# A change to a kernel

A Trainium2 kernel in raw Bass. Each change is traced through the code before it is run; then its result is given, and at the end why.

## The inputs

From the reference program:

~~~python
kernel_name = 'mk_cond_resid_d1_seqx_r4_ac04f9'
~~~

The reference program's inputs, by name, type and shape:

~~~text
x: float32 [32, 64, 1024]
cond_512: float32 [32, 128]
L0_cond_weights: float32 [4, 64, 64, 3]
L0_cond_biases: float32 [4, 64]
L0_cond_mod_w: float32 [4, 64, 128]
L0_cond_mod_b: float32 [4, 64]
~~~

## The kernel

This version passes the check below. Parts that the changes do not touch are left out, as marked.

~~~python
from contextlib import ExitStack
import concourse.bass as bass
from concourse import mybir
F32 = mybir.dt.float32
ACT = mybir.ActivationFunctionType
ALU = mybir.AluOpType
AX_X = mybir.AxisListType.X
# ... lines 8 to 15 stand in the diff
    STYLE = cond.shape[1]
    PAIRS = B // 2
    SCALE2 = 1.0 / (C * K * K)
    SCALE = float(SCALE2 ** 0.5)
    EPS = 1e-8
    BP = B + 2
    NR, NF, NH = 3, 5, 7
    EDGE = 3
    XW = L + 6
    NO, NE = 258, 259
    NM = 255
    BASE = 508
    NX, NO_T, NW = 4, 4, 3
    ctx = ExitStack()
    with ctx:
        def sb(name, shape, dt=F32):
            return ctx.enter_context(nc.sbuf_tensor(name, shape, dt))
        def ps(name, shape):
            return ctx.enter_context(nc.psum_tensor(name, shape, F32))
        def sem(name):
            return ctx.enter_context(nc.semaphore(name))
        def bufs(make, name, n, *a):
            return [make(f"{name}{s}", *a) for s in range(n)]
        ident = sb("ident", [P, P])
# ... lines 40 to 55 stand in the diff
        da = sb("da", [P, LAYERS, B])
# ... lines 57 to 70 stand in the diff
        o_st = sb("o_st", [P, 3, C])
        xe = sb("xe", [C, 2, B, 8])
        xse = sb("xse", [C, 2, B, 8])
        x0e = sb("x0e", [P, 2, B, 7])
        ye = sb("ye", [P, 2, B, 6])
        ze = sb("ze", [P, 2, B, 5])
        yc = sb("yc", [P, B])
        zc = sb("zc", [P, B])
        oc = sb("oc", [P, B])
        oe = sb("oe", [C, B, 2, EDGE])
# ... lines 81 to 87 stand in the diff
        t_sb = bufs(sb, "t_sb", 2, [P, 2, NM])
        r_sb = bufs(sb, "r_sb", 2, [P, 2, 2, NM])
        ot = bufs(sb, "ot", NO_T, [P, L])
        p_m2 = ps("p_m2", [P, 2, 512])
        p_m13 = ps("p_m13", [P, 2, 2, 256])
        p_lo = ps("p_lo", [P, 2, 512])
        p_le = ps("p_le", [P, 2, 512])
        p_R, p_H, p_Ho = p_lo, p_le[:, 0], p_le[:, 1]
        padded = sem("padded")
        zeroed = sem("zeroed")
        ident_made = sem("ident_made")
        w_loaded = sem("w_loaded")
        mw_loaded = sem("mw_loaded")
        cond_loaded = sem("cond_loaded")
        mb_loaded = sem("mb_loaded")
# ... lines 103 to 115 stand in the diff
        sqrt_done = sem("sqrt_done")
        w0s_made = sem("w0s_made")
        lo_done = sem("lo_done")
        le_done = sem("le_done")
        uo_made = sem("uo_made")
        ud_made = sem("ud_made")
        A_made = sem("A_made")
        R_done = sem("R_done")
        R_evac = sem("R_evac")
        H_done = sem("H_done")
        H_evac = sem("H_evac")
# ... lines 127 to 132 stand in the diff
        r_made = sem("r_made")
        out_made = sem("out_made")
        edge_put = sem("edge_put")
        stored = bufs(sem, "stored", NO_T)
# ... lines 137 to 142 stand in the diff
            return pvec[:, v, p:p + 1]
        block = ctx.enter_context(nc.Block())
        @block.gpsimd
        def _(pool):
            pool.memset(ident[:], 0.0).then_inc(zeroed, 1)
# ... lines 148 to 181 stand in the diff
                ends = ot[p % NO_T][:]
                ends = bass.AP(ends.tensor, ends.offset, [list(ends.ap[0]), [L - EDGE, 2], [1, EDGE]])
                pool.tensor_copy(ends, oep[:, p]).then_inc(edge_put, 1)
# ... lines 185 to 194 stand in the diff
                sp.dma_start(xin[p % NX][:, 1:1 + L], x[2 * p:2 * p + 2].rearrange("a c l -> (a c) l"))\
                    .then_inc(x_loaded[p % NX], 16)
            def place_H(p):
                w = Hw[p % NW]
                sp.wait_ge(H_sums, p + 1)
                sp.wait_ge(H_evac, p + 1)
                sp.dma_start(w[C:P, 1], w[0:C, 0]).then_inc(H_placed[p % NW], 16)
                sp.dma_start(w[0:C, 1], w[C:P, 0]).then_inc(H_placed[p % NW], 16)
            def store(p):
                sp.wait_ge(out_made, 2 * (p + 1))
                sp.wait_ge(edge_put, p + 1)
# ... lines 206 to 219 stand in the diff
                    load(p + 4)
                if p + 2 < PAIRS:
                    place_H(p + 2)
                store(p)
            for s in range(NO_T):
# ... lines 225 to 273 stand in the diff
                    for s in range(2):
                        rows = slice(s * C, (s + 1) * C)
                        for h in range(2):
                            i0 = h * BASE + first + k
                            ins = pe.matmul(bank[h * C:(h + 1) * C, s, 0:n], w0s[p % 2][rows, k, :],
                                            xin[p % NX][rows, i0:i0 + 2 * n - 1:2], start=(k == 0),
                                            stop=(k == K - 1), skip_group_check=True)
                ins.then_inc(done, 1)
# ... lines 282 to 307 stand in the diff
            def compose_H(p):
# ... lines 309 to 315 stand in the diff
                                        R_sb[s][0:C, 0:NR].rearrange("p a c -> p (a c)"), start=(c == 0),
                                        stop=(c == NF - 1), skip_group_check=True)
                        if c < NF - 1:
                            pe.matmul(p_Ho[s * C:(s + 1) * C, (c + 1) * C:(c + NR) * C], F_st[C:P, c, :],
                                      R_sb[s][C:P, 0:NR - 1].rearrange("p a c -> p (a c)"), start=(c == 0),
                                      stop=(c == NF - 2), skip_group_check=True)
                ins.then_inc(H_done, 1)
            def tap(p, h, s, blk):
                return Hw[p % NW][h * C:(h + 1) * C, 0 if h == s else 1, blk, :]
            def product(p, bank, j, blocks):
                for k, blk in enumerate(blocks):
# ... lines 327 to 381 stand in the diff
                for h in range(2):
# ... lines 383 to 394 stand in the diff
                                        xse[:, side, :, k:k + 6], start=(k == 0), stop=(k == K - 1),
                                        skip_group_check=True)
                ins.then_inc(put["x0e"], 1)
            def edge_y():
                pe.wait_ge(made["x0e"], 1)
                pe.wait_ge(made["y_st"], 1)
# ... lines 401 to 404 left out
                ins.then_inc(put["ye"], 1)
            def edge_z():
                pe.wait_ge(made["ye"], 1)
# ... lines 408 to 410 left out
                ins.then_inc(put["ze"], 1)
            def edge_out():
                pe.wait_ge(made["ze"], 1)
                for k in range(3):
                    for side in range(2):
                        ins = pe.matmul(p_e[side * C:(side + 1) * C, 0:B * EDGE], o_st[:, k, :],
# ... lines 417 to 467 stand in the diff
            def make_A(p):
                wait(act, R_done, p)
                act.activation(A_sb[:, 0:K], G_mv[:], ACT.Copy, scale=pcol(W_E2, p)).then_inc(A_made, 1)
            def evac_R(p):
                act.wait_ge(R_done, p + 1)
                wait(act, H_done, p)
                for s in range(2):
                    act.activation(R_sb[s][:], p_R[:, s, 0:NR * C].rearrange("p (a c) -> p a c", c=C),
                                   ACT.Copy, scale=col(V_E1, p * 2 + s)).then_inc(R_evac, 1)
# ... lines 477 to 491 stand in the diff
                act.activation(t_sb[p % 2][:], p_m2[:, :, 0:NM], ACT.Identity, scale=pcol(W_D3, p), bias=pcol(W_C, p))\
                   .then_inc(t_made, 1)
# ... lines 494 to 532 stand in the diff
                    evac_odd(p + 1)
                if p + 2 < PAIRS:
                    scale_w0(p + 2)
                if p == 0:
                    act.wait_ge(made["c"], 2)
# ... lines 538 to 545 left out
        def _(dve):
            n_step = [0]
            last = [None]
            def step(ins, name=None):
                if name:
                    ins.then_inc(made[name], 1)
# ... lines 552 to 556 left out
            def then():
                dve.wait_ge(*last[0])
            def tt(o, a, b, op, name=None):
                step(dve.tensor_tensor(o, a, b, op), name)
            def ts(o, a, s1, s2=None, op0=ALU.mult, op1=ALU.bypass, name=None):
                if s2 is None:
                    step(dve.tensor_scalar(o, a, s1, None, op0), name)
                else:
                    step(dve.tensor_scalar(o, a, s1, s2, op0, op1), name)
            def stt(o, a, s1, b, op0, op1, name=None):
                step(dve.scalar_tensor_tensor(out=o, in0=a, scalar=s1, in1=b, op0=op0, op1=op1), name)
            for b in range(NX):
                dve.memset(xin[b][:, 0:1], 0.0)
# ... lines 570 to 608 stand in the diff
                dve.wait_ge(t_made, p + 1)
                wait(dve, out_made, 2 * (p - 1))
                xs = xin[p % NX][:, EDGE + 1:]
                xs = bass.AP(xs.tensor, xs.offset, [list(xs.ap[0]), [BASE, 2], [2, NM], [1, 2]])
                dve.tensor_tensor(r_sb[p % 2][:].rearrange("p h a m -> p h m a"), xs,
                                  t_sb[p % 2][:].unsqueeze(3).to_broadcast([P, 2, NM, 2]), ALU.add).then_inc(r_made, 1)
            def finish(p):
                dve.wait_ge(m13_done, p + 1)
                dve.wait_ge(r_made, p + 1)
                wait(dve, stored[p % NO_T], 16 * (p // NO_T))
                for h in range(2):
                    n0 = EDGE + h * BASE
                    o = ot[p % NO_T][:, n0 + 2 * h:n0 + 2 * NM].rearrange("p (m a) -> p a m", a=2)
                    dve.scalar_tensor_tensor(out=o, in0=p_m13[:, h, :, h:NM], scalar=pcol(W_D3, p),
# ... lines 623 to 677 stand in the diff
                    tt(d[side], src(side, width), bc(scale, rows, width), ALU.mult)
                then()
                for side in range(2):
                    stt(d[side], bc(offset, rows, width), times, d[side], ALU.mult, ALU.add,
                        name if side and name else None)
            def one_after_the_other(side, width):
# ... lines 684 to 686 left out
            def edge_x0():
                dve.wait_ge(put["x0e"], 1)
                edge(x0e[0:C], one_below_the_other, lo, 6, V_A0, V_B0, None)
                then()
                ts(x0e[C:P, :, :, 0:6], x0e[0:C, :, :, 1:7], 1.0, name="x0e")
            def edge_y():
                dve.wait_ge(put["ye"], 1)
# ... lines 694 to 697 left out
            def edge_z():
                dve.wait_ge(put["ze"], 1)
                edge(ze, one_after_the_other, all_, 4, V_E2, V_SB2, "ze")
            def edge_out():
                dve.wait_ge(put["oe"], 1)
                for op in range(3):
                    for side in range(2):
                        d = oe[:, :, side, :]
                        if op == 0:
                            tt(d, one_below_the_other(side, EDGE), bc(V_D3, lo, EDGE), ALU.mult)
                        elif op == 1:
                            ts(d, d, bias[0:C, 3:4], op0=ALU.add)
                        else:
                            first = 4 if side else 1
                            tt(d, d, xe[:, side, :, first:first + EDGE], ALU.add, "oe" if side else None)
# ... lines 713 to 731 stand in the diff
    import numpy as _np
    import concourse.bacc as _bacc
    from concourse import mybir as _mybir
# ... lines 735 to 746 left out
~~~

## The check

Each version is built for the chip and then run in the instruction-level simulator with its race detector on. The run must end, and the outputs must be finite and agree with the reference within bounds. A version can fail by a data race, a semaphore race, a deadlock, NaN or inf, wrong values, a read of memory that it has not written, or a refusal by the build. The simulator fills memory that was never written with NaN and refuses most reads of bytes that still belong to an earlier tile.

## Change 1, to the kernel above

~~~diff
--- before.py
+++ after.py
@@ -8,8 +8,8 @@
 P = 128
 BLUR = (1, 3, 3, 1)
 BLURS = (1, 6, 15, 20, 15, 6, 1)
-V_S0, V_A0, V_B0, V_E1, V_E2, V_D3, V_SB1, V_SB2, NVEC = range(9)
-W_S0, W_D3, W_C, W_E2, NPV = range(5)
+V_A0, V_B0, V_E1, V_E2, V_D3, V_SB1, V_SB2, NVEC = range(8)
+W_S0, W_D3, W_C, W_E2, W_A0, NPV = range(6)
 def modulated_conv_kernel(nc, x, cond, weights, biases, mod_w, mod_b, out):
     B, C, L = x.shape
     LAYERS, _, _, K = weights.shape
@@ -40,16 +40,15 @@
         wn = sb("wn", [C, LAYERS, C, K])
         mwn = sb("mwn", [P, 2, STYLE])
         cn = sb("cn", [B, STYLE])
-        bn = sb("bn", [LAYERS, 2, C])
         biases2 = sb("biases2", [P, 2, LAYERS])
         mbias, bias = biases2[:, 0], biases2[:, 1]
-        mwT = sb("mwT", [P, LAYERS, 2, C])
+        mwT = sb("mwT", [P, LAYERS, C])
         cT = sb("cT", [P, B])
         style = sb("style", [P, LAYERS, B])
         style2 = sb("style2", [P, LAYERS, B])
         wsq = sb("wsq", [C, LAYERS, C, K])
         wsum = sb("wsum", [C, LAYERS, C])
-        wsumT = sb("wsumT", [C, LAYERS, 2, C])
+        wsumT = sb("wsumT", [P, LAYERS, C])
         dt_ = sb("dt_", [P, LAYERS, B])
         dq = sb("dq", [P, LAYERS, B])
         dr = sb("dr", [P, LAYERS, B])
@@ -57,14 +56,15 @@
         dm = sb("dm", [P, LAYERS, B])
         vec = sb("vec", [P, NVEC, BP])
         pvec = sb("pvec", [P, NPV, PAIRS])
-        coef = sb("coef", [C, len(BLURS) + len(BLUR), 1])
-        prod = sb("prod", [C, K, len(BLURS), C])
-        blur1 = sb("blur1", [C, 2 * NF, C])
-        blur = sb("blur", [C, 2, 6, C])
+        cid2 = sb("cid2", [C, 12, C])
+        cid1 = sb("cid1", [C, 8, C])
+        coef = sb("coef", [C, len(BLUR), 1])
+        prod = sb("prod", [C, K, len(BLUR), C])
         F_st = sb("F_st", [P, NF, C])
         V_st = sb("V_st", [P, K, C])
         G_mv = sb("G_mv", [P, K, C])
         w0T = sb("w0T", [P, K, C])
+        w2T = sb("w2T", [P, K, C])
         sqrt_warm = sb("sqrt_warm", [P, 1])
         y_st = sb("y_st", [P, 6, C])
         z_st = sb("z_st", [P, 3, P])
@@ -81,7 +81,7 @@
         oep = sb("oep", [P, PAIRS, 2, EDGE])
         xin = bufs(sb, "xin", NX, [P, XW])
         w0s = bufs(sb, "w0s", 2, [P, K, C])
-        u = [bufs(sb, f"u{s}_", 2, [P, 3, 260]) for s in range(2)]
+        u = bufs(sb, "u", 2, [P, 2, 3, 260])
         A_sb = sb("A_sb", [P, K + 1, C])
         R_sb = bufs(sb, "R_sb", 2, [P, NR, C])
         Hw = bufs(sb, "Hw", NW, [P, 2, NH + 3, C])
@@ -103,13 +103,12 @@
         b_loaded = sem("b_loaded")
         e_loaded = sem("e_loaded")
         x_loaded = bufs(sem, "x_loaded", NX)
-        put = {n: sem(f"put_{n}") for n in ("styleT", "w0T", "w2T", "wsumT", "mbias", "bias", "style", "demod",
+        put = {n: sem(f"put_{n}") for n in ("styleT", "w0T", "w2T", "wsumT", "style", "demod",
                                             "GT", "FT", "oT", "x0e", "ye", "ze", "oe", "yc", "zc", "oc")}
         coef_made = sem("coef_made")
         blur_step = sem("blur_step")
-        blurred = {n: sem(f"blurred_{n}") for n in ("1_twice", "3", "1")}
         copied = {n: sem(f"copied_{n}") for n in ("styleT", "wsumT", "w0T", "G_mv", "V_st", "F_st", "w2T", "o_st")}
-        made = {n: sem(f"made_{n}") for n in ("wsum", "style2", "dt", "s0", "bias", "vec", "y_st", "D3",
+        made = {n: sem(f"made_{n}") for n in ("cid", "wsum", "style2", "dt", "s0", "e2", "e1", "a0", "vec", "y_st", "z_st",
                                               "zc", "xse", "x0e", "ye", "ze", "yc", "c", "oe", "oep")}
         dve_step = sem("dve_step")
         act_step = sem("act_step")
@@ -127,6 +126,7 @@
         H_added = sem("H_added")
         H_sums = sem("H_sums")
         H_placed = bufs(sem, "H_placed", NW)
+        H_crossed = sem("H_crossed")
         m2_done = sem("m2_done")
         m13_done = sem("m13_done")
         t_made = sem("t_made")
@@ -137,6 +137,8 @@
         def wait(eng, s, value):
             if value > 0:
                 eng.wait_ge(s, value)
+        def placed(p):
+            return p // NW + (p % NW > 0)
         def col(v, n):
             return vec[:, v, n:n + 1]
         def pcol(v, p):
@@ -148,34 +150,34 @@
             pool.wait_ge(zeroed, 1)
             pool.affine_select(out=ident[:], in_=ident[:], compare_op=ALU.not_equal, fill=1.0, base=0,
                                pattern=[[-1, P]], channel_multiplier=1).then_inc(ident_made, 1)
-            for j, v in enumerate(BLURS + BLUR):
-                pool.memset(coef[:, j], float(v)).then_inc(coef_made, 1)
-            for t in (blur1, blur, z_st, xe, x0e, ye, ze):
+            for t in (cid2, cid1, z_st, xe, x0e, ye, ze, y_st):
                 pool.memset(t[:], 0.0).then_inc(zeroed, 1)
-            pool.wait_ge(zeroed, 8)
+            for j, v in enumerate(BLUR):
+                pool.memset(coef[:, j], v / 4).then_inc(coef_made, 1)
+            pool.wait_ge(made["s0"], 1)
+            pool.wait_ge(e_loaded, 32)
+            for side in range(2):
+                pool.tensor_tensor(xse[:, side], xe[:, side],
+                                   style[0:C, 0, :].unsqueeze(2).to_broadcast([C, B, 8]), ALU.mult)\
+                    .then_inc(made["xse"], 1)
+            pool.wait_ge(zeroed, 9)
+            pool.wait_ge(copied["w2T"], 1)
+            for dst, src in ((z_st[C:P, 0, 0:C], w2T[C:P, 0]), (z_st[0:C, 1, 0:C], w2T[0:C, 1]),
+                             (z_st[0:C, 1, C:P], w2T[0:C, 0]), (z_st[C:P, 1, 0:C], w2T[C:P, 2]),
+                             (z_st[C:P, 1, C:P], w2T[C:P, 1]), (z_st[0:C, 2, C:P], w2T[0:C, 2])):
+                pool.tensor_copy(dst, src).then_inc(made["z_st"], 1)
+            pool.wait_ge(t_made, 1)
             pool.wait_ge(w_loaded, 16)
-            pool.wait_ge(coef_made, len(BLURS + BLUR))
-            n_step = 0
-            for dst, layer, j0, n, name in ((blur1[:], 1, 0, len(BLURS), "1_twice"),
-                                            (blur[:, 1], 3, len(BLURS), len(BLUR), "3"),
-                                            (blur[:, 0], 1, len(BLURS), len(BLUR), "1")):
-                for k in range(K):
-                    pool.tensor_tensor(prod[:, k, 0:n], wn[:, layer, :, k].unsqueeze(1).to_broadcast([C, n, C]),
-                                       coef[:, j0:j0 + n].to_broadcast([C, n, C]), ALU.mult).then_inc(blur_step, 1)
-                    n_step += 1
-                for k in range(K):
-                    pool.wait_ge(blur_step, n_step)
-                    pool.tensor_tensor(dst[:, k:k + n], dst[:, k:k + n], prod[:, k, 0:n], ALU.add)\
-                        .then_inc(blurred[name] if k == K - 1 else blur_step, 1)
-                    n_step += k < K - 1
-                pool.wait_ge(blurred[name], 1)
-                if name == "1_twice":
-                    pool.wait_ge(made["s0"], 1)
-                    pool.wait_ge(e_loaded, 32)
-                    for side in range(2):
-                        pool.tensor_tensor(xse[:, side], xe[:, side],
-                                           vec[0:C, V_S0, 0:B].unsqueeze(2).to_broadcast([C, B, 8]), ALU.mult)\
-                            .then_inc(made["xse"], 1)
+            pool.wait_ge(coef_made, len(BLUR))
+            n = len(BLUR)
+            for k in range(K):
+                pool.tensor_tensor(prod[:, k], wn[:, 1, :, k].unsqueeze(1).to_broadcast([C, n, C]),
+                                   coef[:].to_broadcast([C, n, C]), ALU.mult).then_inc(blur_step, 1)
+            for k in range(K):
+                pool.wait_ge(blur_step, K + k)
+                pool.tensor_tensor(y_st[0:C, k:k + n], y_st[0:C, k:k + n], prod[:, k], ALU.add).then_inc(blur_step, 1)
+            pool.wait_ge(blur_step, 2 * K)
+            pool.tensor_copy(y_st[C:P, 4:6], y_st[0:C, 2:4]).then_inc(made["y_st"], 1)
             pool.wait_ge(made["oep"], 2)
             for p in range(PAIRS):
                 wait(pool, stored[p % NO_T], 16 * (p // NO_T))
@@ -185,10 +187,6 @@
         @block.sync
         def _(sp):
             sp.dma_start(wn[:], weights.rearrange("l o i k -> o l i k")).then_inc(w_loaded, 16)
-            sp.dma_start(mwn[:], mod_w.rearrange("(t l) c s -> (l c) t s", t=2)).then_inc(mw_loaded, 16)
-            sp.dma_start(cn[:], cond).then_inc(cond_loaded, 16)
-            sp.dma_start(bn[:, 0, :], mod_b).then_inc(mb_loaded, 16)
-            sp.dma_start(bn[:, 1, :], biases).then_inc(b_loaded, 16)
             def load(p):
                 wait(sp, le_done, p - NX + 1)
                 wait(sp, r_made, p - NX + 1)
@@ -206,14 +204,11 @@
                 sp.dma_start(out[2 * p:2 * p + 2].rearrange("a c l -> (a c) l"), ot[p % NO_T][:])\
                     .then_inc(stored[p % NO_T], 16)
             sp.wait_ge(padded, NX)
-            load(0)
-            load(1)
+            for p in range(4):
+                load(p)
             sp.wait_ge(zeroed, 5)
             sp.dma_start(xe[:, 0, :, 1:8], x[:, :, 0:7].rearrange("b c n -> c b n")).then_inc(e_loaded, 16)
             sp.dma_start(xe[:, 1, :, 0:7], x[:, :, L - 7:L].rearrange("b c n -> c b n")).then_inc(e_loaded, 16)
-            load(2)
-            load(3)
-            place_H(0)
             place_H(1)
             for p in range(PAIRS):
                 if p + 4 < PAIRS:
@@ -225,49 +220,56 @@
                 sp.wait_ge(stored[s], 16 * (PAIRS // NO_T))
         @block.tensor
         def _(pe):
-            def taps_transposed(l, c0):
+            def taps_transposed(l, bank, c0):
                 for k in range(K):
                     for h in range(2):
-                        ins = pe.matmul(p_m13[h * C:(h + 1) * C, 0, c0 // 256, c0 % 256 + k * C:c0 % 256 + (k + 1) * C],
+                        ins = pe.matmul(bank[h * C:(h + 1) * C, c0 + k * C:c0 + (k + 1) * C],
                                         wn[:, l, :, k], ident[0:C, 0:C], start=True, stop=True)
                 return ins
-            def biases_down(j, bank):
-                for h in range(2):
-                    ins = pe.matmul(bank[h * C:(h + 1) * C, 0:LAYERS], bn[:, j, :], ident[0:LAYERS, 0:LAYERS],
-                                    start=True, stop=True)
+            def blurred_taps(l, bank, cid, n):
+                for k in range(K):
+                    for h in range(2):
+                        b0 = 2 + h - k
+                        ins = pe.matmul(bank[h * C:(h + 1) * C, 0:n * C], wn[:, l, :, k],
+                                        cid[:, b0:b0 + 2 * n - 1:2, :], start=(k == 0), stop=(k == K - 1),
+                                        skip_group_check=True)
                 return ins
+            b_m13 = [p_m13[:, h].rearrange("p a n -> p (a n)") for h in range(2)]
             pe.wait_ge(ident_made, 1)
-            pe.wait_ge(w_loaded, 16)
-            taps_transposed(0, 0).then_inc(put["w0T"], 1)
             pe.wait_ge(mw_loaded, 16)
             pe.wait_ge(cond_loaded, 16)
+            pe.transpose(p_m2[:, 0, 2 * P:2 * P + B], cn[:], ident[0:B, 0:B])
             for t in range(2):
-                pe.transpose(p_m2[:, 0, t * P:(t + 1) * P], mwn[:, t, :], ident[:])
-            pe.transpose(p_m2[:, 0, 2 * P:2 * P + B], cn[:], ident[0:B, 0:B]).then_inc(put["styleT"], 1)
-            pe.wait_ge(mb_loaded, 16)
-            biases_down(0, p_le[:, 0]).then_inc(put["mbias"], 1)
-            pe.wait_ge(b_loaded, 16)
-            biases_down(1, p_le[:, 1]).then_inc(put["bias"], 1)
+                ins = pe.transpose(p_m2[:, 0, t * P:(t + 1) * P], mwn[:, t, :], ident[:])
+            ins.then_inc(put["styleT"], 1)
+            pe.wait_ge(w_loaded, 16)
+            taps_transposed(0, b_m13[0], 0).then_inc(put["w0T"], 1)
+            pe.wait_ge(copied["styleT"], 1)
+            for l in range(LAYERS):
+                for h in range(2):
+                    ins = pe.matmul(p_m2[h * C:(h + 1) * C, 1, l * B:(l + 1) * B], mwT[:, l], cT[:],
+                                    start=True, stop=True, skip_group_check=True)
+            ins.then_inc(put["style"], 1)
+            for a in range(K):
+                for h in range(2):
+                    ins = pe.matmul(b_m13[1][h * C:(h + 1) * C, a * C:(a + 1) * C], wn[:, 3, :, K - 1 - a],
+                                    ident[0:C, 0:C], start=True, stop=True)
+            ins.then_inc(put["GT"], 1)
             pe.wait_ge(made["wsum"], 1)
             for l in range(LAYERS):
-                ins = pe.transpose(p_lo[0:C, 0, l * C:(l + 1) * C], wsum[:, l, :], ident[0:C, 0:C])
+                for h in range(2):
+                    ins = pe.matmul(p_lo[h * C:(h + 1) * C, 0, l * C:(l + 1) * C], wsum[:, l, :], ident[0:C, 0:C],
+                                    start=True, stop=True)
             ins.then_inc(put["wsumT"], 1)
-            pe.wait_ge(copied["styleT"], 1)
-            for l in range(LAYERS):
-                ins = pe.matmul(p_m2[:, 1, l * B:(l + 1) * B], mwT[:, l].rearrange("p a c -> p (a c)"), cT[:],
-                                start=True, stop=True)
-            ins.then_inc(put["style"], 1)
-            pe.wait_ge(zeroed, 2)
-            for a in range(K):
-                for h in range(2):
-                    ins = pe.matmul(p_m13[h * C:(h + 1) * C, 1, 0, a * C:(a + 1) * C], wn[:, 3, :, K - 1 - a],
-                                    ident[0:C, 0:C], start=True, stop=True)
-            ins.then_inc(put["GT"], 1)
             pe.wait_ge(copied["wsumT"], 1)
             pe.wait_ge(made["style2"], 1)
-            for l in range(LAYERS):
-                ins = pe.matmul(p_m2[:, 0, l * B:(l + 1) * B], wsumT[:, l].rearrange("p a c -> p (a c)"),
-                                style2[0:C, l, :], start=True, stop=True)
+            for j in range(2):
+                for r in range(2):
+                    l = 2 * r + j
+                    for h in range(2):
+                        ins = pe.matmul(p_m2[h * C:(h + 1) * C, r, 256 + j * B:256 + (j + 1) * B],
+                                        wsumT[r * C:(r + 1) * C, l], style2[r * C:(r + 1) * C, l, :],
+                                        start=True, stop=True, skip_group_check=True)
             ins.then_inc(put["demod"], 1)
             def layer0(p, bank, n, first, done):
                 for k in range(K):
@@ -282,26 +284,26 @@
             def layer0_odd(p):
                 pe.wait_ge(w0s_made, p + 1)
                 pe.wait_ge(x_loaded[p % NX], 16 * (p // NX + 1))
-                wait(pe, uo_made, 2 * p)
+                wait(pe, uo_made, p)
                 if p > 0:
                     pe.wait_ge(R_evac, 2 * (p + 1))
                 layer0(p, p_lo, NO, 1, lo_done)
             def layer0_even(p):
-                wait(pe, ud_made, 2 * p)
+                wait(pe, ud_made, p)
                 wait(pe, H_evac, min(p + 1, PAIRS))
                 wait(pe, H_sums, min(p + 1, PAIRS))
                 layer0(p, p_le, NE, 0, le_done)
             def compose_R(p):
                 pe.wait_ge(A_made, p + 1)
                 wait(pe, R_evac, 2 * p)
-                pe.wait_ge(uo_made, 2 * max(p, 1))
+                pe.wait_ge(uo_made, max(p, 1))
                 for b, (even, odd) in enumerate(((((0, 2), 0), ((1,), 0)),
                                                  (((1,), 1), ((0, 2), 0)),
                                                  (((0, 2), 1), ((1, 3), 1)))):
                     for s in range(2):
                         rows = slice(s * C, (s + 1) * C)
                         for h, (blocks, to) in enumerate((even, odd)):
-                            ins = pe.matmul(p_R[h * C:(h + 1) * C, s, to * C:(to + len(blocks)) * C], V_st[rows, b, :],
+                            ins = pe.matmul(p_R[h * C:(h + 1) * C, s, to * C:(to + len(blocks)) * C], V_st[rows, K - 1 - b, :],
                                             A_sb[rows, blocks[0]:blocks[-1] + 1:2, :], start=(b == 0),
                                             stop=(b == K - 1), skip_group_check=True)
                 ins.then_inc(R_done, 1)
@@ -309,7 +311,7 @@
                 wait(pe, H_evac, p)
                 wait(pe, H_sums, p)
                 pe.wait_ge(R_evac, 2 * (p + 1))
-                pe.wait_ge(ud_made, 2 * max(p, 1))
+                pe.wait_ge(ud_made, max(p, 1))
                 for c in range(NF):
                     for s in range(2):
                         ins = pe.matmul(p_H[s * C:(s + 1) * C, c * C:(c + NR) * C], F_st[0:C, c, :],
@@ -327,55 +329,49 @@
                     for s in range(2):
                         for h in range(2):
                             ins = pe.matmul(bank(h)[s * C:(s + 1) * C], tap(p, h, s, blk),
-                                            u[p % 2][s][h * C:(h + 1) * C, j, k:k + NM], start=(k == 0),
+                                            u[p % 2][h * C:(h + 1) * C, s, j, k:k + NM], start=(k == 0),
                                             stop=(k == len(blocks) - 1), skip_group_check=True)
                 return ins
             def product_2(p):
-                pe.wait_ge(H_placed[p % NW], 32 * (p // NW + 1))
-                pe.wait_ge(uo_made, 2 * (p + 1))
+                if p == 0:
+                    pe.wait_ge(H_crossed, 2)
+                else:
+                    pe.wait_ge(H_placed[p % NW], 32 * placed(p))
+                pe.wait_ge(uo_made, p + 1)
                 wait(pe, t_made, p)
                 product(p, lambda h: p_m2[:, h, 0:NM], 1, (7, 8, 9, 0)).then_inc(m2_done, 1)
             def product_1(p):
-                pe.wait_ge(ud_made, 2 * (p + 1))
+                pe.wait_ge(ud_made, p + 1)
                 wait(pe, out_made, 2 * p)
                 product(p, lambda h: p_m13[:, h, 0, 0:NM], 0, (6, 4, 2, 0))
             def product_3(p):
                 product(p, lambda h: p_m13[:, h, 1, 0:NM], 2, (5, 3, 1)).then_inc(m13_done, 1)
-            pe.wait_ge(copied["w0T"], 1)
             layer0_odd(0)
-            pe.wait_ge(made["bias"], 1)
-            wait(pe, w0s_made, 1)
             layer0(0, p_le, NE, 0, le_done)
+            pe.wait_ge(copied["V_st"], 1)
+            compose_R(0)
+            pe.wait_ge(made["cid"], 1)
+            pe.wait_ge(made["dt"], 1)
+            blurred_taps(1, p_m2[:, 1], cid2, NF).then_inc(put["FT"], 1)
+            taps_transposed(2, b_m13[0], 256).then_inc(put["w2T"], 1)
             pe.wait_ge(made["vec"], 1)
-            pe.wait_ge(blurred["1_twice"], 1)
-            for m in range(NF):
-                ins = pe.transpose(p_m2[:, 1, m * C:(m + 1) * C],
-                                   blur1[:, 2 * m:2 * m + 2, :].rearrange("p t i -> p (t i)"), ident[0:C, 0:C])
-            ins.then_inc(put["FT"], 1)
-            taps_transposed(2, 256).then_inc(put["w2T"], 1)
-            pe.wait_ge(made["dt"], 1)
             for k in range(K):
                 for h in range(2):
                     ins = pe.matmul(p_m2[h * C:(h + 1) * C, 0, 0:B], wn[:, 1, :, k], vec[0:C, V_B0, 0:B],
                                     start=(k == 0), stop=(k == K - 1), skip_group_check=True)
             ins.then_inc(put["yc"], 1)
-            pe.wait_ge(copied["V_st"], 1)
-            pe.wait_ge(ud_made, 2)
-            compose_R(0)
+            pe.wait_ge(copied["F_st"], 1)
+            compose_H(0)
+            pe.wait_ge(copied["G_mv"], 1)
+            blurred_taps(3, b_m13[1], cid1, 3).then_inc(put["oT"], 1)
+            compose_R(1)
+            pe.wait_ge(made["z_st"], 6)
+            pe.wait_ge(made["yc"], 1)
             pe.wait_ge(copied["w2T"], 1)
-            pe.wait_ge(made["yc"], 1)
             for k in range(3):
                 ins = pe.matmul(p_m13[:, 0, 0, 0:B], z_st[:, k, :], yc[:], start=(k == 0), stop=(k == 2))
             ins.then_inc(put["zc"], 1)
-            pe.wait_ge(copied["F_st"], 1)
-            compose_H(0)
-            pe.wait_ge(blurred["3"], 1)
-            pe.wait_ge(copied["G_mv"], 1)
-            for m in range(3):
-                ins = pe.transpose(p_m13[:, 1, 0, m * C:(m + 1) * C],
-                                   blur[:, 1, 2 * m:2 * m + 2, :].rearrange("p t i -> p (t i)"), ident[0:C, 0:C])
-            ins.then_inc(put["oT"], 1)
-            compose_R(1)
+            compose_H(1)
             pe.wait_ge(made["zc"], 1)
             pe.wait_ge(copied["o_st"], 1)
             for k in range(3):
@@ -383,12 +379,10 @@
                     ins = pe.matmul(p_m13[h * C:(h + 1) * C, 1, 0, 0:B], o_st[:, k, :], zc[:], start=(k == 0),
                                     stop=(k == 2), skip_group_check=True)
             ins.then_inc(put["oc"], 1)
-            compose_H(1)
-            pe.wait_ge(zeroed, 8)
             p_e = p_m2[:, 0]
             def edge_x0():
                 pe.wait_ge(made["xse"], 2)
-                pe.wait_ge(made["yc"], 1)
+                pe.wait_ge(zeroed, 9)
                 for k in range(K):
                     for side in range(2):
                         ins = pe.matmul(p_e[side * C:(side + 1) * C, 0:B * 6], w0T[0:C, k, :],
@@ -417,51 +411,54 @@
                                         ze[:, side, :, k:k + EDGE], start=(k == 0), stop=(k == 2),
                                         skip_group_check=True)
                 ins.then_inc(put["oe"], 1)
-            edge_x0()
             for p in range(PAIRS):
                 if p + 1 < PAIRS:
                     layer0_odd(p + 1)
                     layer0_even(p + 1)
-                if p == 0:
+                if p == 1:
                     pe.wait_ge(made["x0e"], 1)
-                if p == 1:
+                if p == 2:
                     pe.wait_ge(made["ze"], 1)
-                if p == 2:
+                if p == 3:
                     pe.wait_ge(made["oe"], 1)
                 product_2(p)
                 if p + 2 < PAIRS:
                     compose_R(p + 2)
                 product_1(p)
+                if p < 3:
+                    pe.wait_ge(t_made, p + 1)
                 if p == 0:
-                    pe.wait_ge(t_made, 1)
+                    edge_x0()
+                if p == 1:
                     edge_y()
-                if p == 1:
-                    pe.wait_ge(t_made, 2)
+                if p == 2:
                     edge_out()
                 if p + 2 < PAIRS:
                     compose_H(p + 2)
                 product_3(p)
-                if p == 0:
+                if p == 1:
                     edge_z()
         @block.scalar
         def _(act):
             def copy(o, a, signal=act_step):
                 act.activation(o, a, ACT.Copy).then_inc(signal, 1)
+            act.dma_start(mwn[:], mod_w.rearrange("(t l) c s -> (l c) t s", t=2)).then_inc(mw_loaded, 16)
+            act.dma_start(cn[:], cond).then_inc(cond_loaded, 16)
+            for h in range(2):
+                act.dma_start(mbias[h * C:(h + 1) * C], mod_b.rearrange("l c -> c l"), allow_slow_non_contiguous=True)\
+                   .then_inc(mb_loaded, 16)
+            for h in range(2):
+                act.dma_start(bias[h * C:(h + 1) * C], biases.rearrange("l c -> c l"), allow_slow_non_contiguous=True)\
+                   .then_inc(b_loaded, 16)
             act.wait_ge(padded, 1)
             act.activation(sqrt_warm[:], xin[0][:, 0:1], ACT.Sqrt)
+            act.wait_ge(put["styleT"], 1)
+            copy(cT[:], p_m2[:, 0, 2 * P:2 * P + B])
+            copy(mwT[:], p_m2[:, 0, 0:2 * P].rearrange("p (l c) -> p l c", c=C), copied["styleT"])
             act.wait_ge(put["w0T"], 1)
             copy(w0T[:], p_m13[:, 0, 0, 0:3 * C].rearrange("p (k c) -> p k c", c=C), copied["w0T"])
-            act.wait_ge(put["styleT"], 1)
-            copy(cT[:], p_m2[:, 0, 2 * P:2 * P + B])
-            for h in range(2):
-                copy(mwT[:, :, h, :], p_m2[:, 0, 0:2 * P].rearrange("p (l c) -> p l c", c=C),
-                     copied["styleT"] if h else act_step)
             act.wait_ge(put["wsumT"], 1)
-            for h in range(2):
-                copy(wsumT[:, :, h, :], p_lo[0:C, 0, 0:LAYERS * C].rearrange("p (l c) -> p l c", c=C),
-                     copied["wsumT"] if h else act_step)
-            act.wait_ge(put["GT"], 1)
-            copy(G_mv[:], p_m13[:, 1, 0, 0:K * C].rearrange("p (a c) -> p a c", c=C), copied["G_mv"])
+            copy(wsumT[:], p_lo[:, 0, 0:LAYERS * C].rearrange("p (l c) -> p l c", c=C), copied["wsumT"])
             def scale_w0(p):
                 wait(act, le_done, p - 1)
                 act.activation(w0s[p % 2][:], w0T[:], ACT.Copy, scale=pcol(W_S0, p)).then_inc(w0s_made, 1)
@@ -477,15 +474,13 @@
             def evac_odd(p):
                 act.wait_ge(lo_done, p + 1)
                 wait(act, m13_done, p - 1)
-                for s in range(2):
-                    act.activation(u[p % 2][s][:, 1, 0:NO], p_lo[:, s, 0:NO], ACT.Copy, scale=col(V_A0, p * 2 + s))\
-                       .then_inc(uo_made, 1)
+                act.activation(u[p % 2][:, :, 1, 0:NO], p_lo[:, :, 0:NO], ACT.Copy).then_inc(uo_made, 1)
             def evac_H(p):
                 act.wait_ge(H_done, p + 1)
                 wait(act, m13_done, p - NW + 1)
-                wait(act, H_placed[p % NW], 32 * (p // NW))
-                act.activation(Hw[p % NW][:, 0, 0:NH], p_H[:, 0:NH * C].rearrange("p (a c) -> p a c", c=C), ACT.Copy)\
-                   .then_inc(H_evac, 1)
+                wait(act, H_placed[p % NW], 32 * placed(p - NW))
+                act.activation(Hw[p % NW][:, 0, 0:NH], p_H[:, 0:NH * C].rearrange("p (a c) -> p a c", c=C), ACT.Copy,
+                               scale=pcol(W_A0, p)).then_inc(H_evac, 1)
             def scale_2(p):
                 act.wait_ge(m2_done, p + 1)
                 wait(act, r_made, p - 1)
@@ -494,39 +489,37 @@
             act.wait_ge(copied["w0T"], 1)
             act.wait_ge(made["s0"], 1)
             scale_w0(0)
-            scale_w0(1)
-            act.wait_ge(w_loaded, 16)
-            act.wait_ge(padded, NX + 2)
-            V = wn[:, 2].rearrange("o i k -> o k i")
-            for b in range(K):
-                copy(V_st[0:C, b], V[:, K - 1 - b])
-                copy(V_st[C:P, b], V[:, K - 1 - b], copied["V_st"] if b == K - 1 else act_step)
+            act.wait_ge(put["GT"], 1)
+            copy(G_mv[:], p_m13[:, 1, 0, 0:K * C].rearrange("p (a c) -> p a c", c=C), copied["G_mv"])
             act.wait_ge(made["dt"], 1)
             act.activation(dq[:], dt_[:], ACT.Sqrt).then_inc(sqrt_done, 1)
-            act.wait_ge(made["vec"], 1)
+            act.wait_ge(w_loaded, 16)
+            V = wn[:, 2].rearrange("o i k -> o k i")
+            copy(V_st[0:C], V)
+            copy(V_st[C:P], V, copied["V_st"])
+            evac_odd(0)
+            act.wait_ge(made["e2"], 1)
             act.wait_ge(copied["G_mv"], 1)
+            act.wait_ge(padded, NX + 2)
             make_A(0)
-            evac_odd(0)
+            act.wait_ge(made["e1"], 1)
+            evac_R(0)
             act.wait_ge(put["FT"], 1)
             act.activation(F_st[:], p_m2[:, 1, 0:NF * C].rearrange("p (a c) -> p a c", c=C), ACT.Copy,
                            scale=1.0 / 32).then_inc(copied["F_st"], 1)
-            act.wait_ge(zeroed, 4)
+            make_A(1)
             act.wait_ge(put["w2T"], 1)
-            w2T = p_m13[:, 0, 1, 0:3 * C].rearrange("p (k c) -> p k c", c=C)
-            copy(z_st[C:P, 0, 0:C], w2T[C:P, 0])
-            copy(z_st[0:C, 1, 0:C], w2T[0:C, 1])
-            copy(z_st[0:C, 1, C:P], w2T[0:C, 0])
-            copy(z_st[C:P, 1, 0:C], w2T[C:P, 2])
-            copy(z_st[C:P, 1, C:P], w2T[C:P, 1])
-            copy(z_st[0:C, 2, C:P], w2T[0:C, 2], copied["w2T"])
-            evac_R(0)
-            make_A(1)
+            copy(w2T[:], p_m13[:, 0, 1, 0:3 * C].rearrange("p (k c) -> p k c", c=C), copied["w2T"])
+            scale_w0(1)
+            act.wait_ge(made["a0"], 1)
             evac_H(0)
+            act.wait_ge(H_sums, 1)
+            act.activation(Hw[0][0:C, 1], Hw[0][C:P, 0], ACT.Copy).then_inc(H_crossed, 1)
+            evac_R(1)
+            make_A(2)
             act.wait_ge(put["oT"], 1)
             act.activation(o_st[:], p_m13[:, 1, 0, 0:3 * C].rearrange("p (a c) -> p a c", c=C), ACT.Copy,
                            scale=0.125).then_inc(copied["o_st"], 1)
-            evac_R(1)
-            make_A(2)
             evac_H(1)
             for p in range(PAIRS):
                 if p + 1 < PAIRS:
@@ -570,39 +563,40 @@
                 dve.memset(xin[b][:, 1 + L:XW], 0.0).then_inc(padded, 1)
             for t in (vec, A_sb):
                 dve.memset(t[:], 0.0).then_inc(padded, 1)
+            dve.wait_ge(ident_made, 1)
+            dve.wait_ge(zeroed, 3)
+            for cid, coefs in ((cid2, BLURS), (cid1, BLUR)):
+                for j, v in enumerate(coefs):
+                    ts(cid[:, 2 + j], ident[0:C, 0:C], float(v),
+                       name="cid" if cid is cid1 and j == len(coefs) - 1 else None)
             dve.wait_ge(w_loaded, 16)
             tt(wsq[:], wn[:], wn[:], ALU.mult)
             then()
             step(dve.tensor_reduce(wsum[:], wsq[:], AX_X, ALU.add), "wsum")
-            dve.wait_ge(put["mbias"], 1)
-            ts(mbias, p_le[:, 0, 0:LAYERS], 1.0)
-            then()
-            dve.wait_ge(put["bias"], 1)
-            ts(bias, p_le[:, 1, 0:LAYERS], 1.0, name="bias")
             dve.wait_ge(put["style"], 1)
+            dve.wait_ge(mb_loaded, 32)
             dve.wait_ge(padded, NX + 1)
             tt(style[:], p_m2[:, 1, 0:LAYERS * B].rearrange("p (l b) -> p l b", b=B),
                mbias.unsqueeze(2).to_broadcast([P, LAYERS, B]), ALU.add)
             then()
+            tt(style2[:], style[:], style[:], ALU.mult, "style2")
             ts(pvec[0:C, W_S0], style[0:C, 0, 0:B:2], 1.0)
-            ts(pvec[C:P, W_S0], style[C:P, 0, 1:B:2], 1.0)
-            ts(vec[:, V_S0, 0:B], style[:, 0, :], 1.0, name="s0")
-            tt(style2[:], style[:], style[:], ALU.mult, "style2")
+            ts(pvec[C:P, W_S0], style[C:P, 0, 1:B:2], 1.0, name="s0")
             def make_diffs(p):
-                for s in range(2):
-                    dve.wait_ge(le_done, p + 1)
-                    dve.wait_ge(uo_made, 2 * p + s + 1)
-                    wait(dve, m13_done, p - 1)
-                    even = p_le[:, s, 0:NO]
-                    even = bass.AP(even.tensor, even.offset, [list(even.ap[0]), [1, 2], [1, NO]])
-                    dve.scalar_tensor_tensor(out=u[p % 2][s][:, 0:3:2, 0:NO], in0=even, scalar=col(V_A0, p * 2 + s),
-                                             in1=u[p % 2][s][:, 1, 0:NO].unsqueeze(1).to_broadcast([P, 2, NO]),
-                                             op0=ALU.mult, op1=ALU.subtract).then_inc(ud_made, 1)
+                dve.wait_ge(le_done, p + 1)
+                dve.wait_ge(uo_made, p + 1)
+                wait(dve, m13_done, p - 1)
+                even = p_le[:, :, 0:NO]
+                even = bass.AP(even.tensor, even.offset, [list(even.ap[0]), list(even.ap[1]), [1, 2], [1, NO]])
+                dve.tensor_tensor(u[p % 2][:, :, 0:3:2, 0:NO], even,
+                                  u[p % 2][:, :, 1, 0:NO].unsqueeze(2).to_broadcast([P, 2, 2, NO]), ALU.subtract)\
+                   .then_inc(ud_made, 1)
             def sum_taps(p):
                 dve.wait_ge(H_evac, p + 1)
                 w = Hw[p % NW]
-                dve.tensor_tensor(w[:, 0, 1:6], p_Ho[:, C:6 * C].rearrange("p (a c) -> p a c", c=C), w[:, 0, 1:6],
-                                  ALU.add).then_inc(H_added, 1)
+                dve.scalar_tensor_tensor(out=w[:, 0, 1:6], in0=p_Ho[:, C:6 * C].rearrange("p (a c) -> p a c", c=C),
+                                         scalar=pcol(W_A0, p), in1=w[:, 0, 1:6], op0=ALU.mult, op1=ALU.add)\
+                   .then_inc(H_added, 1)
                 dve.wait_ge(H_added, p + 1)
                 dve.tensor_tensor(w[:, 0, 9:6:-1], w[:, 0, 2:7:2], w[:, 0, 1:6:2], ALU.add).then_inc(H_sums, 1)
             def add_x(p):
@@ -623,55 +617,55 @@
                                              in1=r_sb[p % 2][:, h, :, h:NM], op0=ALU.mult, op1=ALU.add)\
                        .then_inc(out_made, 1)
             dve.wait_ge(put["demod"], 1)
-            ts(dt_[:], p_m2[:, 0, 0:LAYERS * B].rearrange("p (l b) -> p l b", b=B), SCALE2, EPS,
+            ts(dt_[:].rearrange("p (r j) b -> p r (j b)", r=2), p_m2[:, :, 256:256 + 2 * B], SCALE2, EPS,
                ALU.mult, ALU.add, "dt")
             dve.wait_ge(sqrt_done, 1)
             step(dve.reciprocal(dr[:], dq[:]))
             then()
-            tt(da[:], dr[:], dr[:], ALU.mult)
-            then()
-            tt(da[:], da[:], dt_[:], ALU.mult)
-            then()
-            ts(da[:], da[:], -0.5 * SCALE, 1.5 * SCALE, ALU.mult, ALU.add)
-            then()
-            tt(dm[:], dr[:], da[:], ALU.mult)
-            then()
+            tt(da[:], dr[:], dt_[:], ALU.mult)
+            then()
+            stt(da[:], da[:], -0.5 * SCALE, dr[:], ALU.mult, ALU.mult)
+            then()
+            stt(dm[:], da[:], 1.5 * SCALE, dr[:], ALU.add, ALU.mult)
+            then()
+            halves = [(slice(s * C, (s + 1) * C), slice(s, B, 2)) for s in range(2)]
+            for s, (rows, of) in enumerate(halves):
+                tt(pvec[rows, W_E2], style[rows, 3, of], dm[rows, 2, of], ALU.mult, "e2" if s else None)
+            tt(vec[:, V_E1, 0:B], style[:, 2, :], style[:, 1, :], ALU.mult, "e1")
+            for s, (rows, of) in enumerate(halves):
+                tt(pvec[rows, W_A0], dm[rows, 1, of], dm[rows, 0, of], ALU.mult, "a0" if s else None)
+            dve.wait_ge(b_loaded, 32)
+            ts(vec[:, V_B0, 0:B], dm[:, 1, :], bias[:, 0:1], name="vec")
+            make_diffs(0)
             tt(vec[:, V_E2, 0:B], style[:, 3, :], dm[:, 2, :], ALU.mult)
-            tt(pvec[0:C, W_E2], style[0:C, 3, 0:B:2], dm[0:C, 2, 0:B:2], ALU.mult)
-            tt(pvec[C:P, W_E2], style[C:P, 3, 1:B:2], dm[C:P, 2, 1:B:2], ALU.mult)
-            tt(vec[:, V_E1, 0:B], style[:, 2, :], style[:, 1, :], ALU.mult)
             tt(vec[:, V_A0, 0:B], dm[:, 1, :], dm[:, 0, :], ALU.mult)
-            ts(vec[:, V_B0, 0:B], dm[:, 1, :], bias[:, 0:1], name="vec")
             ts(vec[:, V_D3, 0:B], dm[:, 3, :], 1.0)
-            ts(pvec[0:C, W_D3], dm[0:C, 3, 0:B:2], 1.0)
-            ts(pvec[C:P, W_D3], dm[C:P, 3, 1:B:2], 1.0)
+            for rows, of in halves:
+                ts(pvec[rows, W_D3], dm[rows, 3, of], 1.0)
             ts(vec[:, V_SB1, 0:B], style[:, 2, :], bias[:, 1:2])
             ts(vec[:, V_SB2, 0:B], style[:, 3, :], bias[:, 2:3])
             then()
-            make_diffs(0)
             dve.wait_ge(put["yc"], 1)
             tt(yc[:], p_m2[:, 0, 0:B], vec[:, V_E1, 0:B], ALU.mult)
             then()
             stt(yc[:], vec[:, V_SB1, 0:B], 2.0, yc[:], ALU.mult, ALU.add, "yc")
+            sum_taps(0)
+            dve.wait_ge(H_sums, 1)
+            dve.tensor_scalar(Hw[0][C:P, 1], Hw[0][0:C, 0], 1.0, None, ALU.mult).then_inc(H_crossed, 1)
             dve.wait_ge(put["zc"], 1)
             tt(zc[:], p_m13[:, 0, 0, 0:B], vec[:, V_E2, 0:B], ALU.mult)
             then()
             tt(zc[:], zc[:], vec[:, V_SB2, 0:B], ALU.add, "zc")
-            sum_taps(0)
+            sum_taps(1)
+            dve.wait_ge(put["oc"], 1)
+            tt(oc[:], p_m13[:, 1, 0, 0:B], vec[:, V_D3, 0:B], ALU.mult)
+            then()
+            for s, (rows, of) in enumerate(halves):
+                ts(pvec[rows, W_C], oc[rows, of], bias[rows, 3:4], op0=ALU.add, name="c")
+            dve.wait_ge(zeroed, 9)
             def bc(v, rows, width):
                 return vec[rows, v, 0:B].unsqueeze(2).to_broadcast([rows.stop - rows.start, B, width])
             lo, all_ = slice(0, C), slice(0, P)
-            dve.wait_ge(put["oc"], 1)
-            tt(oc[:], p_m13[:, 1, 0, 0:B], vec[:, V_D3, 0:B], ALU.mult)
-            then()
-            for s in range(2):
-                rows = slice(s * C, (s + 1) * C)
-                ts(pvec[rows, W_C], oc[rows, s:B:2], bias[rows, 3:4], op0=ALU.add, name="c")
-            sum_taps(1)
-            dve.wait_ge(blurred["1"], 1)
-            ts(y_st[0:C], blur[:, 0], 0.25)
-            ts(y_st[C:P, 2:6], blur[:, 0, 0:4], 0.25, name="y_st")
-            dve.wait_ge(zeroed, 8)
             def edge(dst, src, rows, width, scale, offset, name, times=1.0):
                 d = [dst[:, side, :, 1 - side:1 - side + width] for side in range(2)]
                 for side in range(2):
@@ -713,19 +707,20 @@
                     then()
                 for s in range(2):
                     ts(oep[s * C:(s + 1) * C], oe[:, s:B:2], 1.0, name="oep")
-            edge_x0()
             for p in range(PAIRS):
                 if p + 1 < PAIRS:
                     make_diffs(p + 1)
                 add_x(p)
                 if p == 0:
+                    edge_x0()
+                if p == 1:
                     edge_y()
-                if p == 1:
+                if p == 2:
                     edge_out()
                 if p + 2 < PAIRS:
                     sum_taps(p + 2)
                 finish(p)
-                if p == 0:
+                if p == 1:
                     edge_z()
 _INS = ["x", "cond_512", "L0_cond_weights", "L0_cond_biases", "L0_cond_mod_w", "L0_cond_mod_b"]
 def kernel(**inputs):
~~~

### Trace

1. Hunks, in order.
   - V_S0 goes, W_A0 comes. `bn` goes, and mwT/wsumT change shape. cid2, cid1 and w2T are new; prod shrinks; u becomes `[P, 2, 3, 260]`, double-buffered.
   - Semaphores: `blurred`, `put["mbias"]` and `put["bias"]` go. cid, e2, e1, a0, z_st and H_crossed come. `placed(p)` replaces the H_placed counts.
   - Pool: new memset list, xse from style, z_st copies, and y_st built after `t_made`.
   - SP: four loads up front, no place_H(0). Small DMAs move to the scalar queue, biases loaded transposed.
   - PE: blurred_taps by matmul, a new setup order, edge work shifted one pair later.
   - ACT: one evac_odd per pair, A0 moved into evac_H, a half-swap of Hw[0].
   - DVE: cid fills, demod by rows, sum_taps(1) now ahead of the oc read.

2. Zeroed counts. The ident memset gives 1; eight tensors bring 9. DVE waits 3 (cid2, cid1 done). SP waits 5, reaching xe, before the edge DMAs. Pool, PE and DVE wait 9. All match the list order.

3. Do cid indices stay inside? `b0 = 2 + h - k` runs 0..3. For n=5 the last index is 3+8=11 of 12; for n=3 it is 3+4=7 of 8. The product is coef[2m+h-k]·w, the old blurred tap t=2m+h. Blocks outside the fills are zero. PE waits `made["cid"]`, on the last fill. Values hold.

4. Demod: l=2r+j contracts rows r*C and writes bank r of p_m2, columns 256+j*B. Row tiles stay in separate banks, as the Trainium skill's PSUM page demands of concurrent row tiles. DVE reads `p_m2[:, :, 256:256 + 2 * B]` as (r j) b, matching l. FT later overwrites columns up to 320 of bank 1, behind `made["dt"]`.

5. Biases: two DMAs per semaphore, and DVE waits `mb_loaded, 32` and `b_loaded, 32`, the full totals. Both halves have landed by then.

6. A0 scaling. u is now unscaled odd and even-minus-odd. Hw slot 0 rows s*C hold sample s, and `pvec[rows, W_A0]` uses columns s:B:2. sum_taps scales p_Ho alike before adding. The algebra survives. make_diffs has three free dims and one PSUM input, which is legal.

7. placed(): p=1,2,3 give 1; p=4,5,6 give 2. Slot 0 lacks one placement because pair 0 crosses on chip, so p=3 expects 32. evac_H(3) waits nothing on H_placed[0], but waits m13_done 3-3+1=1, and product_2(0) waited `H_crossed, 2`; the crossing reads are finished. evac_H(0..2) see values at or below 0 and skip.

8. Setup progress. PE compose_R(0) needs A_made 1, which needs e2, dt and demod, all issued earlier. The z_st copies need copied w2T, which ACT issues after make_A(1); PE has already issued w2T. H_sums 1 needs DVE past yc, whose matmul precedes compose_H(0). compose_R(1) precedes evac_R(1). No cycle here.

9. Loop progress. SP blocks in store(0) on edge_put 1, which comes after DVE edge_out at p=2. That needs product_2(2), hence place_H(2), issued before store(0). place_H(3) is needed first by product_2(3). load(4) is also issued before store(0). No cycle.

10. y_st lower half: formerly `y_st[C:P, 2:6]` held blur[0:4]; now only 4:6 is copied and 2:4 is zero. Does edge_y read rows C:P of block 2? The reading lines are left out. Stacking x0e with its shift by one needs either blocks 4:6 or 2:4 in the lower half, not both. This stays undecided.

11. PSUM reuse when product_2(0) begins. Bank 1 of p_m2 held FT, read before `copied["F_st"]`, which PE waited. Bank 0 held yc, read before `made["yc"]`, also waited. edge_x0 on p_m2 follows `t_made, 1`. Clean.

12. PSUM reuse when product_1(0) begins. It writes `p_m13[:, h, 0, 0:NM]`; for h=1 that is bank 1, columns 0:255. PE last put oc there: `p_m13[h * C:(h + 1) * C, 1, 0, 0:B]`. DVE reads it in `tt(oc[:], p_m13[:, 1, 0, 0:B], ...)`. What orders the read before the write?
   - The old code waited `made["x0e"]` before product_2(0), and DVE reached x0e only after oc. That wait now stands at p == 1.
   - PE waits after issuing oc: layer0_odd(1) waits w0s_made 2, x_loaded[1] 16, uo_made 1, R_evac 4. w0s_made 2 and R_evac 4 come from ACT before its loop.
   - layer0_even(1) waits ud_made 1 (make_diffs(0), before oc), H_evac 2 and H_sums 2. H_sums 2 comes from sum_taps(1). The old order put that after the oc read and would have covered it; now `sum_taps(1)` stands before `dve.wait_ge(put["oc"], 1)`.
   - product_2(0) waits H_crossed 2 and uo_made 1, both free of oc.
   - compose_R(2) waits A_made 3, R_evac 4 and uo_made 2. uo_made 2 is evac_odd(1), which ACT issues before `act.wait_ge(made["c"], 2)`.
   - product_1(0) waits ud_made 1; out_made 0 is skipped.
   - `t_made, 1`, which does depend on made["c"], is waited only after product_1(0).

13. So no chain runs from the DVE read of oc to the PE write of the same bytes. The unseen ACT lines follow the c wait and add no PE wait before product_1(0). The many matmuls between give DVE time, so values may well be right, but time is not order. The same gap leaves a TensorE write and a VectorE read on one bank and quadrant unguarded, which the Trainium skill's PSUM page calls a collision when simultaneous.

14. Is zc alike? PE waits `made["zc"]` before oc, so bank 0 is covered. o_st is covered by `copied["o_st"]`. Only oc is exposed.

15. Weighing: the unordered pair in step 12 exists on every schedule and arises at pair 0, before edge_y could matter. The possible y_st fault is later and rests on unseen lines. The forecast is that the race detector reports product_1(0) against the oc read in p_m13 bank 1.

Verdict before the run: it fails with a data race (chance of passing: 10 in 100).

### Result

The version failed with a data race.

~~~text
PsumBankConflict: PSUM bank conflict (core 0): PE WRITE(p_m13) and the earlier DVE READ(p_m13) both use PSUM bank 3, partitions 0-31, and nothing orders them: the earlier instruction is DVE instruction #56 and engine PE is only synchronized with DVE instructions through #55.
Prior Instruction I-2665 : DVE TensorTensor wait:S[put_oc]>=1 out=[dt.float32@oc_set:[[32, 128], [1, 32]]] in=[dt.float32@p_m13_set+512:[[1024, 128], [1, 32]], dt.float32@vec_set+136:[[238, 128], [1, 32]]] op=AluOpType.mult  update:S[dve_step]++1
Current Instruction I-539 :  PE Matmult out=[dt.float32@p_m13_set+512:[[1024, 64], [1, 255]]] in=[dt.float32@u0_set+99840:[[1560, 64], [1, 255]], dt.float32@Hw0_set+82944:[[1280, 64], [1, 64]]] start_tensor_calc=True stop_tensor_calc=False tile_size=(64, 64) tile_position=(64, 0) 
~~~

## Trying a fix

Steps 12 and 13 found this: the message's PE write I-539 is `product_1(0)` in `p_m13` bank 1, PSUM bank 3, and DVE instruction #56, I-2665, is the `oc` read. PE is synchronized only through #55. A repair must make PE wait for `made["c"]` 2 before `product_1(0)`, keeping the new `sum_taps(1)` order.

~~~diff
--- before.py
+++ after.py
@@ -425,4 +425,6 @@
                 if p + 2 < PAIRS:
                     compose_R(p + 2)
+                if p == 0:
+                    pe.wait_ge(made["c"], 2)
                 product_1(p)
                 if p < 3:
~~~

Both increments of `made["c"]` come after `then()` has waited for the `oc` read, so PE cannot write bank 3 before it ends. DVE needs only `oc`, `compose_H(1)` and ACT's setup to reach them, all issued before ACT's own wait on `c`, so no cycle appears. The remaining risk is a later fault that the race hid, above all the lower half of `y_st`, whose reader is left out. Zero blocks there fit a reader that uses blocks 0:2 and 4:6. Chance of passing: 85 in 100.

The patched version passed the check.

In this check no race was reported and the values agree; the patched version was not run on a chip. The patch cures the fault and keeps the new `sum_taps(1)` order. "A repair must" is too strong: the first increment of `made["c"]` already follows the read, so a wait for 1 would order the pair too, and if the new order need not be kept, so would `sum_taps(1)` placed after the oc read, through `H_sums`. "DVE needs only" omits Pool's `z_st` copies, which PE waits for before zc, and SP's edge loads, which Pool waits for before those copies (`e_loaded, 32`). The forecast's `y_st` reader is a guess at left-out lines.

## Why change 1 failed

The rule is in the message and in the Trainium skill's PSUM page: accesses by two engines to one bank and quadrant must be ordered. Before the change, the wait on `made["x0e"]` and the one on `H_sums` both reached past the oc read. On a chip the unordered pair is exposed both to the collision and to a read of overwritten columns; whether timing would make them meet was not run.

The trace in hindsight. Step 12 decided it, walking each PE wait up to `product_1(0)`; step 13 drew the conclusion and named the bank conflict. Step 10 stayed open on left-out `edge_y` lines; the patched version keeps the same `y_st` and its values agree with the reference, so the run settles that doubt for this check. The progress arguments of steps 8 and 9 also fit its pass.

To carry over. When a wait is moved later, or a producer is moved ahead of a PSUM read, list every wait the writing engine still makes before it reuses that bank, and check that one of them follows the read.
